# A change to a kernel

A Trainium2 kernel in raw Bass. Each change is traced through the code before it is run; then its result is given, and at the end why.

## The inputs

From the reference program:

~~~python
kernel_name = 'mk_prb_d2_jaxref_r8_2739e7'
~~~

The reference program's inputs, by name, type and shape:

~~~text
L0_attn_hidden_states: float32 [4, 512, 256]
L0_attn_w_qkv: float32 [768, 256]
L0_attn_b_qkv: float32 [768]
L0_attn_w_out: float32 [256, 256]
L0_attn_b_out: float32 [256]
L0_ffn_gate_weight: float32 [16, 256]
L0_ffn_w_gate: float32 [16, 256, 176]
L0_ffn_w_up: float32 [16, 256, 176]
L0_ffn_w_down: float32 [16, 176, 256]
L0_ffn_ws_gate: float32 [256, 352]
L0_ffn_ws_up: float32 [256, 352]
L0_ffn_ws_down: float32 [352, 256]
L1_attn_w_qkv: float32 [384, 256]
L1_attn_b_qkv: float32 [384]
L1_attn_w_out: float32 [256, 256]
L1_attn_b_out: float32 [256]
L1_ffn_W1: float32 [7, 256, 256]
L1_ffn_Wg: float32 [7, 256, 256]
L1_ffn_W2: float32 [7, 256, 256]
L1_ffn_Ws1: float32 [256, 256]
L1_ffn_Wsg: float32 [256, 256]
L1_ffn_Ws2: float32 [256, 256]
L1_ffn_gate_w: float32 [256, 7]
L1_ffn_gate_b: float32 [7]
L1_ffn_biases: float32 [7]
~~~

## The kernel

This version passes the check below. Parts that the changes do not touch are left out, as marked.

~~~python
import concourse.bass as bass
from concourse import mybir
from contextlib import ExitStack
P = 128
B, S, H = 4, 512, 256
T = B * S
TT = T // P
KH = H // P
QT = S // P
E0, TOP0, F0, FS0 = 16, 4, 176, 352
E1, TOP1, F1 = 7, 3, 256
NE, TOP, F = (E0, E1), (TOP0, TOP1), (F0, F1)
# ... lines 13 to 19 stand in the diff
WE0 = WR0 + 2 * 2 * F0 + H
WE1 = KH * 2 * WD
NCH1 = (E1 + 1) * KH
NFS0, NFS1 = 3, F1 // P
NG, R, HD = 8, 4, 8
EPS = 1e-5
AW0 = KH * 3 * H + KH * H + KH * E0
AW1 = KH * (H + 2 * NG * HD) + KH * H + KH * (E1 + 1)
NSELQ = 2 * 4 * P
# ... lines 29 to 35 stand in the diff
    f32, f32r = mybir.dt.float32, mybir.dt.float32r
    ALU, ACT, AX = mybir.AluOpType, mybir.ActivationFunctionType, mybir.AxisListType
    ctx = ExitStack()
    with ctx:
        i32, u32 = mybir.dt.int32, mybir.dt.uint32
        def place(name, col, shape, dt=f32):
# ... lines 42 to 48 stand in the diff
        st = place("st", SM + 1368, [P, TT, 6])
        mv = place("mv", SM + 1464, [P, TT, 2])
        zero = place("zero", SM + 1496, [P, 2])
        rs = place("rs", SM + 1504, [P, 8, TT])
        lg = place("lg", SM + 1632, [P, TT, E0])
        pr = place("pr", SM + 1888, [P, TT, E0])
# ... lines 55 to 72 stand in the diff
                      "tmp": [TT, k, e], "scan0": [25, e], "scan1": [25, e], "base": [TT, e], "cmpb": [2 * NPAIR[l] * e]}
            return {n: place(f"{n}_{l}", cols[n], [P] + s, u32 if n == "i8" else f32) for n, s in shapes.items()}
# ... lines 75 to 91 stand in the diff
        sgb = [place(f"sgb{l}", a + 3080, [P, 2, F1]) for l, (a, c) in enumerate(two)]
        hb = [place(f"hb{l}", a + 3592, [P, 2, F1]) for l, (a, c) in enumerate(two)]
        hbh = [place(f"hbh{l}", c, [P, 2, 2 * KH, P], f32r) for l, (a, c) in enumerate(two)]
        hbl = [place(f"hbl{l}", c + 1024, [P, 2, 2 * KH, P], f32r) for l, (a, c) in enumerate(two)]
        yb = [place(f"yb{l}", c + 2048, [P, 2, 2, H]) for l, (a, c) in enumerate(two)]
        yg = [place(f"yg{l}", M, [P, B, TOP[l], QT, H]) for l in range(2)]
        shared = (work0 + 4608, M + 12288)
        hs_hi = [place(f"hs_hi{l}", c, [P, 4, S], f32r) for l, c in enumerate(shared)]
        hs_lo = [place(f"hs_lo{l}", c + 2048, [P, 4, S], f32r) for l, c in enumerate(shared)]
        sgs = [place(f"sgs{l}", c + 4096, [P, 2, S]) for l, c in enumerate(shared)]
        hhs = [place(f"hhs{l}", c + 5120, [P, 2, S]) for l, c in enumerate(shared)]
        psum = ctx.enter_context(nc.psum_tensor("psum", [P, 8, 512], f32))
# ... lines 104 to 106 left out
        head_rows = const[:, CF0 - R:CF0]
        before, ones = const[:, CF0:CF0 + P], const[:, CF0 + P:CF0 + 2 * P]
# ... lines 109 to 116 stand in the diff
        def carve(tensor):
# ... lines 118 to 137 left out
        (w0_hi, w0_lo), _ = attention_weights(0, AW0, 3 * H, E0)
# ... lines 139 to 145 left out
        p_hi, p_lo = tr(QT, S), tr(QT, S)
        c_hi, c_lo = tr(KH, S), tr(KH, S)
        vt = tf(KH, S)
        prob = tf(QT, S)
        sm = tf(4, QT)
        work_r1, work_f1 = place("work_r1", M, [P, 13824], f32r), place("work_f1", M + 14848, [P, 7760])
        tr, tf = carve(work_r1), carve(work_f1)
        qc_hi, qc_lo = tr(KH, S), tr(KH, S)
        kc_hi, kc_lo = tr(S), tr(S)
        qs = [tr(S) for _ in range(2)]
        qm = [tr(S) for _ in range(2)]
# ... lines 157 to 166 left out
        s_x, s_c = [sem(f"s_xin{b}") for b in range(B)], sem("s_c")
        s_lt, s_lx, s_zero, s_nm = (sem(n) for n in ("s_lt", "s_lx", "s_zero", "s_nm"))
        s_raw, s_split, s_wh = sem("s_raw"), sem("s_split"), sem("s_wh")
# ... lines 170 to 175 left out
        a_cx, a_ch, a_cl, a_o, a_y = (sem(n) for n in ("a_cx", "a_ch", "a_cl", "a_o", "a_y"))
        f_gu, f_s, f_h, f_hi, f_lo, f_dn, f_y = (sem(n) for n in ("f_gu", "f_s", "f_h", "f_hi", "f_lo", "f_dn", "f_y"))
        s_out = sem("s_out")
        m_mask, m_pre, m_tot, m_slot = (sem(n) for n in ("m_mask", "m_pre", "m_tot", "m_slot"))
# ... lines 180 to 187 stand in the diff
        m_th, m_hh, m_hl, m_d, m_y = (sem(n) for n in ("m_th", "m_hh", "m_hl", "m_d", "m_y"))
        m_yg, m_fin = [sem(f"m_yg{b}") for b in range(B)], sem("m_fin")
        def pairs(l, n):
            return n + l * NPAIR[0]
        def pairs_by_two(l, step, n):
            return step * (n + l * (NPAIR[0] // 2))
        def tiles(l, n):
            return n + l * B * NFS0
        def batches(l, n):
            return n + l * B
        def layers(l, n):
            return n + l
# ... lines 200 to 206 stand in the diff
        b_km = sem("b_km")
        b_pv, b_ot, b_ox, b_rc, b_on, b_nt = (sem(n) for n in ("b_pv", "b_ot", "b_ox", "b_rc", "b_on", "b_nt"))
        b_nh, b_nl, b_o, b_y = (sem(n) for n in ("b_nh", "b_nl", "b_o", "b_y"))
# ... lines 210 to 220 stand in the diff
            return 2 * k + b if layer == 1 and b < 2 else 2 * b + k
# ... lines 222 to 231 left out
        @block.sync
# ... lines 233 to 242 stand in the diff
                n = ROWS[l] // PAD
                sp.dma_start(xg[l].rearrange("(n p) h -> n p h", p=PAD),
# ... lines 245 to 255 stand in the diff
                    sp.wait_ge(m_tx, pairs(l, j - 1))
# ... lines 257 to 311 stand in the diff
        def _(pool):
# ... lines 313 to 315 left out
            def high(o, i):
                return nc.gpsimd.tensor_tensor(o, i, zero[:, 0:1].broadcast_to([P, i.shape[1]]), ALU.add)
            def root(layer, b):
                pool.wait_ge(s_ve, layer * B + b + 1)
                nc.gpsimd.tensor_tensor(rs[:, 2, b * QT:(b + 1) * QT], rs[:, 0, b * QT:(b + 1) * QT],
                                        zero[:, 1:2].broadcast_to([P, QT]), ALU.pow).then_inc(s_rt, 1)
# ... lines 322 to 327 left out
            def dispatch(l, n):
# ... lines 329 to 332 left out
                    pool.wait_ge(s_xn, (l + 1) * TT)
# ... lines 334 to 341 stand in the diff
                                             xn[l][:, t, :], None).then_inc(m_scat, 16)
            def results(l, j):
# ... lines 344 to 381 stand in the diff
                    ins = nc.gpsimd.tensor_tensor(km[g % 4][:, r, :], ks, head_rows[:, r:r + 1].broadcast_to([P, S]),
                                                  ALU.mult)
                ins.then_inc(b_km, 1)
            def chunk(n):
# ... lines 386 to 392 stand in the diff
                    if b == 0 and g == 1:
                        add_bias(1)
                    u = b * NG + g - 12
                    if 0 <= u < TT:
                        for i in range(TOP1):
                            dispatch(1, u * TOP1 + i)
# ... lines 399 to 409 stand in the diff
                nc.tensor.matmul(o, w_hi, x_hi, start=first, stop=False)
                nc.tensor.matmul(o, w_hi, x_lo, start=False, stop=False)
                return nc.tensor.matmul(o, w_lo, x_hi, start=False, stop=last)
# ... lines 413 to 432 left out
            def to_tokens(bank, y_hi, y_lo, w_hi, w_lo, first, last):
                for t in range(QT):
                    tok = slice(t * P, (t + 1) * P)
                    ins = mm3(psum[:, bank + t // 2, (t % 2) * H:(t % 2 + 1) * H], y_hi[:, tok], y_lo[:, tok],
                              w_hi, w_lo, first and t % 2 == 0, last and t % 2 == 1)
                return ins
# ... lines 439 to 443 left out
            def shared_up(l, j, nf):
# ... lines 445 to 447 left out
                tok = slice(k * S, (k + 1) * S)
# ... lines 449 to 455 stand in the diff
                k, f = j // nf, j % nf
# ... lines 457 to 463 stand in the diff
                if j >= 1:
                    pe.wait_ge(m_xl, pairs(l, j))
# ... lines 466 to 514 left out
            def experts_ready(l, j):
# ... lines 516 to 526 stand in the diff
                offs = {}
# ... lines 528 to 606 left out
            pe.wait_ge(s_lc, 1)
# ... lines 608 to 614 stand in the diff
            project0(0, 4, 0, 0)
# ... lines 616 to 758 left out
            project(0, 0, psum[:, 2, :])
# ... lines 760 to 765 stand in the diff
            pe.wait_ge(b_ks, 1)
# ... lines 767 to 805 left out
        def _(act):
            def copy(o, i):
                return nc.scalar.copy(o, i)
# ... lines 809 to 823 left out
            def shared(l, nf):
                for j in range(B * nf):
                    act.wait_ge(f_gu, tiles(l, j + 1))
                    nc.scalar.activation(sgs[l][:, j % 2, :], psum[:, j % 2, :], ACT.Silu).then_inc(f_s, 1)
# ... lines 828 to 835 stand in the diff
                    act.wait_ge(m_u, pairs(l, j - 1))
                copy(xbh[l][:, j % 2].rearrange("p c t -> p (c t)"), psum[:, 4, :]).then_inc(m_xh, 1)
# ... lines 838 to 843 left out
            def hidden_high(l, j):
                act.wait_ge(m_th, pairs(l, j + 1))
                if j >= 2:
                    act.wait_ge(m_d, pairs(l, j - 1))
                copy(hbh[l][:, j % 2].rearrange("p c t -> p (c t)"), psum[:, 5, :]).then_inc(m_hh, 1)
            def pair_out(l, j):
# ... lines 850 to 856 stand in the diff
                    if j + 1 < NPAIR[l]:
                        pair_high(l, j + 1)
                    if j < NPAIR[l]:
                        pair_silu(l, j)
                    if 0 <= j - 1 < NPAIR[l]:
                        hidden_high(l, j - 1)
                    if j >= 2:
                        pair_out(l, j - 2)
                    weights(j)
            for b in range(B):
                normalised(0, b)
                if b >= 1:
# ... lines 869 to 875 stand in the diff
                    nc.scalar.activation(qk_hi[:, n, :], psum[:, o0 + n, :], ACT.Identity, bias=bq0[:, n:n + 1]).then_inc(a_hi, 1)
# ... lines 877 to 884 left out
            def attention0(b, last):
# ... lines 886 to 896 left out
                for c in range(KH):
                    act.wait_ge(a_cx, b * 2 + (c + 1))
                    copy(c_hi[:, c, :], psum[:, c, :]).then_inc(a_ch, 1)
                if not last:
                    values_by_key0(b + 1)
# ... lines 902 to 908 stand in the diff
            shared(0, NFS0)
# ... lines 910 to 923 left out
            act.wait_ge(m_scat, scattered(0, 16 * TT * TOP0))
# ... lines 925 to 936 stand in the diff
                    nc.scalar.activation(qc_hi[:, n, :], o, ACT.Identity, bias=bq1[:, n:n + 1]).then_inc(b_hi, 1)
                else:
                    nc.scalar.activation(kv[:], o, ACT.Identity, bias=bq1[:, 2:3]).then_inc(b_kv, 1)
# ... lines 940 to 953 left out
            def stage(b, s, last):
# ... lines 955 to 958 left out
                for t in range(QT):
# ... lines 960 to 976 left out
                    elif stacks:
# ... lines 978 to 981 left out
                        if t == 2 and following and s in (NG - 3, NG - 2):
# ... lines 983 to 988 stand in the diff
            normalised(1, B - 2)
# ... lines 990 to 1009 left out
                    stage(b, s, False)
# ... lines 1011 to 1024 stand in the diff
                b, k = n // KH, n % KH
                copy(on_hi[:, k, b * S:(b + 1) * S], psum[:, n, :]).then_inc(b_nh, 1)
# ... lines 1027 to 1035 left out
        def _(dve):
# ... lines 1037 to 1051 left out
            def root(layer, b):
                tiles = slice(b * QT, (b + 1) * QT)
                ve, r0, t1, rstd = (rs[:, i, tiles] for i in (0, 2, 3, 4))
                dve.wait_ge(s_rt, layer * B + b + 1)
                then(v.tensor_tensor(t1, r0, r0, ALU.mult))
                then(v.tensor_tensor(t1, t1, ve, ALU.mult))
                then(v.tensor_scalar(t1, t1, -0.5, 1.5, ALU.mult, ALU.add))
                then(v.tensor_tensor(rstd, r0, t1, ALU.mult))
                v.scalar_tensor_tensor(out=rs[:, 7, tiles], in0=mv[:, tiles, 0], scalar=-1.0, in1=rstd,
                                       op0=ALU.mult, op1=ALU.mult).then_inc(s_nm, 1)
# ... lines 1062 to 1079 left out
            def note(ins):
                done[0] += 1
                ins.then_inc(s_dve, 1)
            def noted():
                dve.wait_ge(s_dve, done[0])
# ... lines 1085 to 1090 left out
            def mask_steps(l):
                e, k, q = NE[l], TOP[l], rt[l]
                p, r8, m8, i8, fi, oh, mask = pr[:, :, 0:e], q["r8"], q["m8"], q["i8"], q["fi"], q["oh"], q["mask"]
# ... lines 1094 to 1128 left out
            def place_totals(l, bank):
                e, q = NE[l], rt[l]
                note(v.memset(q["scan0"][:], 0.0))
                note(v.memset(q["scan1"][:], 0.0))
                noted()
                dve.wait_ge(m_pre, layers(l, 1))
                note(v.tensor_copy(q["scan0"][:, 9:25, :], psum[:, bank, 256:256 + TT * e].rearrange("p (t e) -> p t e", e=e)))
                v.tensor_copy(q["base"][:], psum[:, bank, 0:TT * e].rearrange("p (t e) -> p t e", e=e)).then_inc(m_tot, 1)
                dve.wait_ge(m_tot, layers(l, 1))
            def slot_steps(l):
                e, k, q, nb = NE[l], TOP[l], rt[l], 2 * NPAIR[l]
                p, fi, oh, tmp, base = pr[:, :, 0:e], q["fi"], q["oh"], q["tmp"], q["base"]
# ... lines 1141 to 1205 left out
                v.tensor_scalar(eid[0:1, 0:nb], small[0:1, 0:nb], -1.0, float((WE0, WE1)[l]),
                                ALU.add, ALU.mult).then_inc(m_slot, 1)
                dve.wait_ge(m_slot, layers(l, 1))
# ... lines 1209 to 1214 stand in the diff
                    dve.wait_ge(f_s, tiles(l, j + 1))
                    v.tensor_tensor(hhs[l][:, j % 2, :], sgs[l][:, j % 2, :], psum[:, 2 + j % 2, :], ALU.mult).then_inc(f_h, 1)
                    if j % nf == 0 and j:
                        add_shared(j // nf - 1)
                    between(j, 0)
                    dve.wait_ge(f_hi, tiles(l, j + 1))
                    v.tensor_tensor(hs_lo[l][:, j % 4, :], hhs[l][:, j % 2, :], hs_hi[l][:, j % 4, :].bitcast(f32),
                                    ALU.subtract).then_inc(f_lo, 1)
                    between(j, 1)
# ... lines 1224 to 1232 stand in the diff
                                xbh[l][:, j % 2].rearrange("p c t -> p (c t)").bitcast(f32), ALU.subtract).then_inc(m_xl, 1)
            def pair_hidden(l, j):
                dve.wait_ge(m_sg, pairs(l, j + 1))
# ... lines 1236 to 1240 left out
                v.tensor_tensor(hb[l][:, :, 0:F[l]], sgb[l][:, :, 0:F[l]], g[:, :, F[l]:2 * F[l]], ALU.mult).then_inc(m_h, 1)
            def hidden_low(l, j):
# ... lines 1243 to 1258 stand in the diff
                    if j + 1 < NPAIR[l]:
                        pair_index(l, j + 1)
                        pair_low(l, j + 1)
                    if j < NPAIR[l]:
# ... lines 1263 to 1282 stand in the diff
                    v.scalar_tensor_tensor(out=qk_lo[:, n, :], in0=psum[:, o0 + n, :], scalar=bq0[:, n:n + 1],
                                           in1=qk_hi[:, n, :].bitcast(f32), op0=ALU.add, op1=ALU.subtract).then_inc(a_lo, 1)
# ... lines 1285 to 1289 left out
            low_parts(0, 0)
# ... lines 1291 to 1297 stand in the diff
            take_logits(0, E0)
# ... lines 1299 to 1311 stand in the diff
            for _ in to_slots:
                pass
# ... lines 1314 to 1320 stand in the diff
                    v.tensor_tensor(v_lo[:, 2 * c:2 * c + 2, :], psum[:, 6 + c, :].rearrange("p (t h) -> p t h", h=H),
                                    v_hi[:, 2 * c:2 * c + 2, :].bitcast(f32), ALU.subtract).then_inc(a_vl, 1)
# ... lines 1323 to 1350 left out
            dve.wait_ge(m_pad, 1)
# ... lines 1352 to 1370 stand in the diff
                if b >= 2:
# ... lines 1372 to 1458 left out
            for n in range(2 * B):
                dve.wait_ge(b_nh, n + 1)
                b, k = n // KH, n % KH
                v.tensor_tensor(on_lo[:, k, b * S:(b + 1) * S], psum[:, n, :], on_hi[:, k, b * S:(b + 1) * S].bitcast(f32),
                                ALU.subtract).then_inc(b_nl, 1)
            dve.wait_ge(s_xb, 2)
            for b in range(B):
# ... lines 1466 to 1476 stand in the diff
    from concourse.bass_utils import run_bass_kernel_spmd
# ... lines 1478 to 1483 left out
    aw0 = np.concatenate([halves(a["L0_ffn_gate_weight"].T), halves(a["L0_attn_w_qkv"].T),
                          halves(a["L0_attn_w_out"].T)], 1)
    gate1 = np.concatenate([a["L1_ffn_gate_w"], zeros(H, 1)], 1)
    aw1 = np.concatenate([halves(gate1), halves(a["L1_attn_w_qkv"].T), halves(a["L1_attn_w_out"].T)], 1)
    def shared(gate, up, down):
        n = gate.shape[1]
        pad = -n % P
        gate, up = (np.concatenate([w, zeros(H, pad)], 1) for w in (gate, up))
        down = np.concatenate([down, zeros(pad, H)], 0)
        return np.concatenate([np.concatenate([halves(gate[:, f:f + P]), halves(up[:, f:f + P]), down[f:f + P]], 1)
                               for f in range(0, n + pad, P)], 0)
# ... lines 1495 to 1519 left out
    const = zeros(P, CF)
# ... lines 1521 to 1526 left out
    const[:, CF0 + 2 * P:CF0 + 2 * P + 16] = np.arange(16)
# ... lines 1528 to 1535 stand in the diff
        const[:, P + 1 + E0 * E0 + e * E1:P + 1 + E0 * E0 + e * E1 + e] = 1.0
# ... lines 1537 to 1552 left out
~~~

## The check

Each version is built for the chip and then run in the instruction-level simulator with its race detector on. The run must end, and the outputs must be finite and agree with the reference within bounds. A version can fail by a data race, a semaphore race, a deadlock, NaN or inf, wrong values, a read of memory that it has not written, or a refusal by the build. The simulator fills memory that was never written with NaN and refuses most reads of bytes that still belong to an earlier tile. The race detector takes semaphore waits and drains, with what follows from them, as order. Queue order serves between TensorE's matmuls and transposes, except in the row-tile case below; on another engine it does not order a compute instruction's write after an earlier compute instruction's read, whatever the distance. It also counts as data races, when nothing orders them, two engines on one PSUM bank and 32-partition quadrant, reads included; two matmuls from different row tiles of one tiling mode into one bank and quadrant; and two Pool instructions in which different Q7 cores both read or both write the same 16 partitions, the cores being counted from each operand's start partition. A wait on an engine's compute instruction covers its earlier compute instructions. Most reads of SBUF or PSUM bytes last written under another tensor's name are refused, padding included.

## Change 1, to the kernel above

~~~diff
--- before.py
+++ after.py
@@ -13,7 +13,7 @@
 NPAIR = tuple(-(-(T * k // P + e - 1) // 2) for e, k in zip(NE, TOP))
 PAD = 4 * P
 ROWS = tuple(-(-2 * n * P // PAD) * PAD for n in NPAIR)
-HX = H + 1
+HX = H + 2
 WD = 2 * KH * P + H
 WC = 2 * KH * P
 WR0 = 2 * 2 * F0 + 2 * H
@@ -29,7 +29,8 @@
 NSELK = 2 * NG * P
 NJ = T // P
 CF0 = P + 1 + E0 * E0 + E1 * E1 + R
-CF = CF0 + 2 * P + 16 + 80 + NJ + TT + 4
+CF = CF0 + 2 * P + 16 + 80 + NJ + TT + 4 + 1
+AWA = AW1 - KH * H
 SBUF0 = 16512
 BF = 6 + 3 + 2 * E1 + 2 * H
 def program(nc, x_in, aw0_in, aw1_in, sel_in, ws0_in, moe0_in, moe1_in, pad_in, const_in, bias_in, out):
@@ -42,7 +43,7 @@
             return nc.alloc_sbuf_tensor_at(name, shape, dt, offset=SBUF0 + 4 * col)
         def sem(name):
             return ctx.enter_context(nc.semaphore(name))
-        SM, M = 4096, 7168
+        SM, M = 4096, 6688
         x = place("x", 0, [P, TT, H])
         const = place("const", SM, [P, CF])
         bias = place("bias", SM + 832, [P, BF])
@@ -55,18 +56,20 @@
         slot = [place(f"slot{l}", SM + 2144 + 64 * l, [P, TT * TOP[l]], i32) for l in range(2)]
         wk = [place(f"wk{l}", SM + 2256 + 64 * l, [P, TT * TOP[l]]) for l in range(2)]
         eid = place("eid", SM + 2368, [P, 80], i32)
-        dest = place("dest", SM + 2448, [P, 4, 2], i32)
-        small = place("small", SM + 2456, [P, 80])
-        xt0, xn0, aw0, work0 = M + 2976, M + 11168, M + 15280, M + 19440
-        buf0, stg0 = M + 34816, M + 42048
-        hole1, hole2, hole3 = M + 13824, M + 22608, M + 45376
-        xn1, xt1, aw1, raw1 = M + 23040, M + 27152, M + 35344, M + 41008
+        dest = place("dest", SM + 2448, [P, 8, 2], i32)
+        share = place("share", SM + 2464, [P, 8, 2])
+        small = place("small", SM + 2480, [P, 80])
+        xt0, xn0, aw0, work0 = M + 2960, M + 11152, M + 15280, M + 19440
+        stg0, buf0 = M + 34816, M + 38464
+        xn1, xt1, aw1, on1 = M + 20528, M + 24656, M + 34912, M + 40576
+        rt1 = on1 + 2048
         xt_hi = [place(f"xt_hi{l}", c, [P, KH, T], f32r) for l, c in enumerate((xt0, xt1))]
         xt_lo = [place(f"xt_lo{l}", c + 4096, [P, KH, T], f32r) for l, c in enumerate((xt0, xt1))]
         xn = [place(f"xn{l}", c, [P, TT, HX]) for l, c in enumerate((xn0, xn1))]
         awr = [place("aw0", aw0, [P, 2 * AW0], f32r), place("aw1", aw1, [P, 2 * AW1 + NSELQ + NSELK], f32r)]
-        raw = [place("raw0", stg0, [P, AW0]), place("raw1", raw1, [P, AW1 + NSELQ + NSELK])]
-        on = place("on", raw1, [P, TT, H])
+        raw0, raw_sel = place("raw0", stg0, [P, AW0]), place("raw_sel", on1, [P, NSELQ + NSELK])
+        raw1 = [place("raw1_a", buf0 + 7176, [P, AWA]), place("raw1_b", aw1 + 2 * AW1, [P, AW1 - AWA])]
+        on = place("on", on1, [P, TT, H])
         def areas(l, cols):
             e, k = NE[l], TOP[l]
             shapes = {"r8": [TT, 8], "m8": [TT, 8], "i8": [TT, 8], "fi": [TT, k], "oh": [TT, k, e], "mask": [TT, e],
@@ -75,17 +78,18 @@
         rt = [areas(0, {"r8": buf0, "m8": buf0 + 128, "i8": buf0 + 256, "fi": buf0 + 384, "oh": buf0 + 448,
                         "mask": buf0 + 1472, "tmp": buf0 + 1728, "scan0": buf0 + 2752, "scan1": buf0 + 3152,
                         "base": buf0 + 3552, "cmpb": buf0 + 3808}),
-              areas(1, {"r8": hole1, "m8": hole1 + 128, "i8": hole1 + 256, "fi": hole1 + 384, "oh": hole1 + 432,
-                        "mask": hole1 + 768, "tmp": hole3, "scan0": hole2, "scan1": hole2 + 176,
-                        "base": hole1 + 880, "cmpb": hole1})]
+              areas(1, {"r8": rt1, "m8": rt1 + 128, "i8": rt1 + 256, "fi": rt1 + 384, "oh": rt1 + 432,
+                        "mask": rt1 + 768, "tmp": rt1 + 992, "scan0": rt1 + 1328, "scan1": rt1 + 1504,
+                        "base": rt1 + 880, "cmpb": rt1})]
         wexp = [place("wexp0", M, [P, E0 * WE0], f32r), place("wexp1", M, [P, E1 * WE1], f32r)]
         ws_raw = place("ws_raw", M, [P, NFS0, WD])
-        wsh = [place("wsh0", work0, [P, NFS0, 2, WD], f32r), place("wsh1", aw1 + 2 * AW1, [P, NFS1, 2, WD], f32r)]
+        w_shared = [[place(f"wsh0_{f}", work0 + 2 * WD * f, [P, 2, WD], f32r) for f in range(NFS0)],
+                    [place(f"wsh1_{f}", c, [P, 2, WD], f32r) for f, c in enumerate((xt1 + 8192, on1 + 4104))]]
         stage0 = place("stage0", stg0, [P, 3, WR0])
-        stage1 = [place(f"stage1_{i}", c, [P, 2, WD]) for i, c in enumerate((aw1 + 2 * AW1 + 2 * WD, M + 24576))]
-        on_hi = place("on_hi", M + 18960, [P, KH, T], f32r)
-        on_lo = place("on_lo", M + 23056, [P, KH, T], f32r)
-        two = ((buf0, buf0 + 4104), (raw1, M + 21504))
+        stage1 = place("stage1", aw1 + 2 * AW1, [P, 4, WD])
+        on_hi = place("on_hi", xt1 - 8192, [P, KH, T], f32r)
+        on_lo = place("on_lo", xt1 - 4096, [P, KH, T], f32r)
+        two = ((buf0, buf0 + 4104), (on1, M + 21504))
         xb = [place(f"xb{l}", a, [P, 2, 2, HX]) for l, (a, c) in enumerate(two)]
         xbh = [place(f"xbh{l}", a + 1032, [P, 2, 2 * KH, P], f32r) for l, (a, c) in enumerate(two)]
         xbl = [place(f"xbl{l}", a + 2056, [P, 2, 2 * KH, P], f32r) for l, (a, c) in enumerate(two)]
@@ -109,8 +113,9 @@
         numbers = const[:, CF0 + 2 * P:CF0 + 2 * P + 16]
         blocks = const[:, CF0 + 2 * P + 16:CF0 + 2 * P + 96]
         fills = const[:, CF0 + 2 * P + 96:CF0 + 2 * P + 96 + NJ]
-        token = const[:, CF - 4 - TT:CF - 4]
-        choice = const[:, CF - 4:CF]
+        token = const[:, CF - 5 - TT:CF - 5]
+        choice = const[:, CF - 5:CF - 1]
+        upper = const[:, CF - 1:CF]
         bq0, bq1 = bias[:, 0:6], bias[:, 6:9]
         gate_b, route_b = bias[:, 9:9 + E1], bias[:, 9 + E1:9 + 2 * E1]
         bo = [bias[:, BF - (2 - i) * H:BF - (1 - i) * H] for i in range(2)]
@@ -180,8 +185,7 @@
         m_init, m_dc, m_scat = sem("m_init"), sem("m_dc"), sem("m_scat")
         m_ws, m_wsh, m_wsl = sem("m_ws"), sem("m_wsh"), sem("m_wsl")
         w_raw, w_hi, w_pool = [sem(f"w_raw{i}") for i in range(3)], sem("w_hi"), sem("w_pool")
-        w_stack, w_dve = sem("w_stack"), sem("w_dve")
-        m_raw, m_whi, m_wlo = [sem(f"m_raw{i}") for i in range(2)], sem("m_whi"), sem("m_wlo")
+        m_raw, m_whi, m_wlo, m_ps = [sem(f"m_raw{i}") for i in range(4)], sem("m_whi"), sem("m_wlo"), sem("m_ps")
         m_xb, m_st = ([sem(f"{n}{i}") for i in range(2)] for n in ("m_xb", "m_st"))
         m_ix, m_tx, m_xh, m_xl = (sem(n) for n in ("m_ix", "m_tx", "m_xh", "m_xl"))
         m_u, m_sg, m_h, m_pad = sem("m_u"), sem("m_sg"), sem("m_h"), sem("m_pad")
@@ -200,7 +204,9 @@
         def scattered(l, n):
             return n + l * 16 * TT * TOP0
         def choices(l, n):
-            return n + l * TOP0
+            return 2 * (n + l * TOP0)
+        def sums(l, b):
+            return b if l == 0 else 2 * B + b
         b_pj, b_kv, b_hi, b_lo, b_vt, b_va = (sem(n) for n in ("b_pj", "b_kv", "b_hi", "b_lo", "b_vt", "b_va"))
         b_sq, b_qs, b_sk, b_ks, b_sn, b_mx = (sem(n) for n in ("b_sq", "b_qs", "b_sk", "b_ks", "b_sn", "b_mx"))
         b_m1, b_m2, b_mt, b_qm, b_st, b_ex = (sem(n) for n in ("b_m1", "b_m2", "b_mt", "b_qm", "b_st", "b_ex"))
@@ -210,11 +216,7 @@
         xg = [nc.dram_tensor(f"xg{l}", (ROWS[l], HX), f32, kind="Internal").ap() for l in range(2)]
         yk = [nc.dram_tensor(f"yk{l}", (TOP[l] * T + PAD, H), f32, kind="Internal").ap() for l in range(2)]
         block = ctx.enter_context(nc.Block())
-        SPLIT_A0, SPLIT_A1 = 1, 2
-        DVE_LOW = (7, 9, 11, 13, 15)
-        def low_counts(e):
-            on_dve = len([n for n in DVE_LOW if n <= e])
-            return e + 1 - on_dve, on_dve
+        SPLIT_A0, SPLIT_A1 = 1, 3
         def expert0(e):
             return wexp[0][:, e * WE0:(e + 1) * WE0]
         def xt_bank(layer, b, k):
@@ -233,10 +235,10 @@
         def _(sp):
             for b in range(B):
                 sp.dma_start(x[:, b * QT:(b + 1) * QT, :],
-                             x_in[b * S:(b + 1) * S, :].rearrange("(t p) h -> p t h", p=P)).then_inc(s_x[b], 16)
+                             x_in[b * S:(b + 1) * S, :].rearrange("(p t) h -> p t h", t=QT)).then_inc(s_x[b], 16)
             sp.dma_start(const[:], const_in).then_inc(s_c, 16)
             sp.dma_start(bias[:], bias_in).then_inc(s_c, 16)
-            sp.dma_start(raw[0][:], aw0_in).then_inc(s_raw, 16)
+            sp.dma_start(raw0[:], aw0_in).then_inc(s_raw, 16)
             sp.dma_start(ws_raw[:], ws0_in.rearrange("(f p) c -> p f c", p=P)).then_inc(m_ws, 16)
             sp.wait_ge(s_split, SPLIT_A0)
             for l in range(2):
@@ -245,11 +247,7 @@
                              pad_in[l * PAD:(l + 1) * PAD, :].unsqueeze(0).broadcast_to([n, PAD, HX])).then_inc(m_init, 16)
             def load_expert(e):
                 if e >= 3:
-                    pool, vector = low_counts(e - 3)
-                    sp.wait_ge(w_pool, pool)
-                    sp.wait_ge(w_stack, e - 2)
-                    if vector:
-                        sp.wait_ge(w_dve, vector)
+                    sp.wait_ge(w_pool, e - 2)
                 sp.dma_start(stage0[:, e % 3, :], moe0_in[e * P:(e + 1) * P, :]).then_inc(w_raw[e % 3], 16)
             def load_pair(l, j):
                 if j >= 2:
@@ -257,55 +255,61 @@
                     sp.wait_ge(m_ix, pairs(l, j - 1))
                 sp.dma_start(xb[l][:, j % 2], xg[l][j * 2 * P:(j + 1) * 2 * P, :].rearrange("(n p) h -> p n h", p=P)
                              ).then_inc(m_xb[j % 2], 16)
-            def load_results(l):
-                for i in range(2):
-                    sp.wait_ge(m_st[i], pairs_by_two(l, 32, len(range(i, NPAIR[l], 2))))
-                for b in range(B):
-                    for k in range(TOP[l]):
-                        r = k * T + b * S
-                        sp.dma_start(yg[l][:, b, k], yk[l][r:r + S, :].rearrange("(t p) h -> p t h", p=P)
-                                     ).then_inc(m_yg[b], 16)
-            for e in range(6):
+            def load_results(l, b, k):
+                r = k * T + b * S
+                sp.dma_start(yg[l][:, b, k], yk[l][r:r + S, :].rearrange("(p t) h -> p t h", t=QT)).then_inc(m_yg[b], 16)
+            for e in range(4):
                 load_expert(e)
             sp.wait_ge(m_scat, scattered(0, 16 * TT * TOP0))
             load_pair(0, 0)
             load_pair(0, 1)
-            for e in range(6, 10):
+            for e in range(4, 10):
                 load_expert(e)
+            more = {3: (10, 11), 4: (12,), 5: (13, 14), 6: (15,)}
             for j in range(2, NPAIR[0]):
                 load_pair(0, j)
-                for e in (2 * j + 6, 2 * j + 7):
-                    if e < E0:
-                        load_expert(e)
-            load_results(0)
-            sp.dma_start(raw[1][:, 0:AW1], aw1_in).then_inc(s_raw, 16)
-            sp.dma_start(raw[1][:, AW1:AW1 + NSELQ + NSELK], sel_in).then_inc(s_raw, 16)
+                for e in more.get(j, ()):
+                    load_expert(e)
+                if j == 12:
+                    sp.wait_ge(w_pool, E0)
+                    sp.dma_start(raw1[0][:], aw1_in[:, 0:AWA]).then_inc(s_raw, 16)
+                    sp.dma_start(raw1[1][:], aw1_in[:, AWA:AW1]).then_inc(s_raw, 16)
+            for i in range(2):
+                sp.wait_ge(m_st[i], pairs_by_two(0, 32, NPAIR[0] // 2))
+            for b in range(B):
+                load_results(0, b, 0)
+                load_results(0, b, 1)
+                if b == 1:
+                    sp.dma_start(raw_sel[:], sel_in).then_inc(s_raw, 16)
             def load_weights(n):
                 if n == 0:
                     sp.wait_ge(b_sq, B * NG)
                     sp.wait_ge(b_sk, B * NG)
-                if n >= 2:
-                    sp.wait_ge(m_wlo, n - 1)
-                if n == 8:
-                    sp.wait_ge(b_o, B)
-                sp.dma_start(stage1[n // 8][:, n % 2, :], moe1_in[n * P:(n + 1) * P, :]).then_inc(m_raw[n % 2], 16)
-            load_weights(0)
-            load_weights(1)
+                if n >= 4:
+                    sp.wait_ge(m_wlo, n - 3)
+                sp.dma_start(stage1[:, n % 4, :], moe1_in[n * P:(n + 1) * P, :]).then_inc(m_raw[n % 4], 16)
+            for n in range(4):
+                load_weights(n)
             sp.wait_ge(m_scat, scattered(1, 16 * TT * TOP1))
             sp.wait_ge(b_nt, 2 * B)
             load_pair(1, 0)
             load_pair(1, 1)
-            for n in range(2, 8):
+            for n in range(4, 10):
                 load_weights(n)
             for j in range(2, NPAIR[1]):
                 load_pair(1, j)
-                for n in (2 * j + 4, 2 * j + 5):
+                for n in (2 * j + 6, 2 * j + 7):
                     if n < NCH1:
                         load_weights(n)
-            load_results(1)
-            for b in range(B):
+            for i in range(2):
+                sp.wait_ge(m_st[i], pairs_by_two(1, 32, len(range(i, NPAIR[1], 2))))
+            for b in range(B):
+                for k in range(TOP1):
+                    load_results(1, b, k)
+            for b in range(B):
+                sp.wait_ge(f_y, batches(1, b + 1))
                 sp.wait_ge(m_fin, b + 1)
-                sp.dma_start(out[b * S:(b + 1) * S, :].rearrange("(t p) h -> p t h", p=P),
+                sp.dma_start(out[b * S:(b + 1) * S, :].rearrange("(p t) h -> p t h", t=QT),
                              x[:, b * QT:(b + 1) * QT, :]).then_inc(s_out, 16)
             sp.wait_ge(s_out, 16 * B)
         @block.gpsimd
@@ -334,8 +338,10 @@
                 if t == 0:
                     if k:
                         pool.wait_ge(m_scat, scattered(l, 16 * TT * k))
-                    nc.gpsimd.tensor_tensor(xn[l][:, :, H:HX].rearrange("p t o -> p (t o)"), token,
-                                            choice[:, k:k + 1].broadcast_to([P, TT]), ALU.add).then_inc(m_dc, 1)
+                    def column(n):
+                        return xn[l][:, :, H + n:H + n + 1].rearrange("p t o -> p (t o)")
+                    nc.gpsimd.tensor_tensor(column(0), token, choice[:, k:k + 1].broadcast_to([P, TT]), ALU.add).then_inc(m_dc, 1)
+                    high(column(1), wk[l][:].rearrange("p (t k) -> p t k", k=TOP[l])[:, :, k]).then_inc(m_dc, 1)
                     pool.wait_ge(m_dc, choices(l, k + 1))
                 at = t * TOP[l] + k
                 nc.gpsimd.indirect_dma_start(xg[l], bass.IndirectOffsetOnAxis(ap=slot[l][:, at:at + 1], axis=0),
@@ -344,38 +350,45 @@
                 pool.wait_ge(m_ix, pairs(l, j + 1))
                 pool.wait_ge(m_y, pairs(l, j + 1))
                 for i in range(2):
-                    nc.gpsimd.indirect_dma_start(yk[l], bass.IndirectOffsetOnAxis(ap=dest[:, j % 4, i:i + 1], axis=0),
+                    nc.gpsimd.indirect_dma_start(yk[l], bass.IndirectOffsetOnAxis(ap=dest[:, j % 8, i:i + 1], axis=0),
                                                  yb[l][:, j % 2, i, :], None).then_inc(m_st[j % 2], 16)
             def low_expert(e):
                 w, r = expert0(e), stage0[:, e % 3, :]
                 pool.wait_ge(w_hi, e + 1)
+                down = slice(WR0 - H, WR0)
+                nc.gpsimd.tensor_tensor(w[:, down], r[:, down], w[:, down].bitcast(f32), ALU.subtract)
                 nc.gpsimd.tensor_tensor(w[:, WR0:WE0], r[:, 0:WE0 - WR0], w[:, 0:WE0 - WR0].bitcast(f32),
                                         ALU.subtract).then_inc(w_pool, 1)
+            def add_results(l, b):
+                pool.wait_ge(m_yg[b], 16 * (TOP[l] + l * TOP0))
+                for k in (0, 2) if l == 0 else (1,):
+                    nc.gpsimd.tensor_tensor(yg[l][:, b, k], yg[l][:, b, k], yg[l][:, b, k + 1], ALU.add).then_inc(m_ps, 1)
+            for f in range(NFS0):
+                pool.wait_ge(m_wsh, f + 1)
+                nc.gpsimd.tensor_tensor(w_shared[0][f][:, 1, :], ws_raw[:, f, :], w_shared[0][f][:, 0, :].bitcast(f32),
+                                        ALU.subtract).then_inc(m_wsl, 1)
             pool.wait_ge(s_c, 32)
             add_bias(0)
-            for f in range(NFS0):
-                pool.wait_ge(m_wsh, f + 1)
-                nc.gpsimd.tensor_tensor(wsh[0][:, f, 1, :], ws_raw[:, f, :], wsh[0][:, f, 0, :].bitcast(f32),
-                                        ALU.subtract).then_inc(m_wsl, 1)
             low_expert(0)
             for n in range(TT * TOP0):
                 dispatch(0, n)
-            for e in range(1, 9):
-                if e not in DVE_LOW:
+            for e in range(1, 13):
+                low_expert(e)
+            more = {0: (13,), 1: (14, 15)}
+            for j in range(NPAIR[0]):
+                results(0, j)
+                for e in more.get(j, ()):
                     low_expert(e)
-            for j in range(NPAIR[0]):
-                for e in (2 * j + 9, 2 * j + 10):
-                    if e < E0 and e not in DVE_LOW:
-                        low_expert(e)
-                results(0, j)
-            pool.wait_ge(s_raw, 3 * 16)
-            high(awr[1][:, 0:AW1], raw[1][:, 0:AW1]).then_inc(s_wh, 1)
-            pool.wait_ge(s_wh, 2)
-            high(awr[1][:, 2 * AW1:2 * AW1 + NSELQ + NSELK], raw[1][:, AW1:AW1 + NSELQ + NSELK])
-            nc.gpsimd.tensor_tensor(awr[1][:, AW1:2 * AW1], raw[1][:, 0:AW1], awr[1][:, 0:AW1].bitcast(f32),
-                                    ALU.subtract).then_inc(s_split, 1)
-            for b in range(B):
-                root(1, b)
+                if j == 16:
+                    for i, c in enumerate((slice(0, AWA), slice(AWA, AW1))):
+                        pool.wait_ge(s_wh, 2 + i)
+                        nc.gpsimd.tensor_tensor(awr[1][:, AW1 + c.start:AW1 + c.stop], raw1[i][:],
+                                                awr[1][:, c].bitcast(f32), ALU.subtract).then_inc(s_split, 1)
+            for b in range(B):
+                add_results(0, b)
+                if b:
+                    root(1, b - 1)
+            root(1, B - 1)
             def key_copies(b, g):
                 pool.wait_ge(b_ks, b * NG + (g + 1))
                 for r in range(R):
@@ -386,7 +399,7 @@
                 if n < E1 * KH:
                     w = wexp[1][:, n * 2 * WD:(n + 1) * 2 * WD]
                     return w[:, 0:WD], w[:, WD:2 * WD]
-                return wsh[1][:, n - E1 * KH, 0, :], wsh[1][:, n - E1 * KH, 1, :]
+                return w_shared[1][n - E1 * KH][:, 0, :], w_shared[1][n - E1 * KH][:, 1, :]
             for b in range(B):
                 for g in range(NG):
                     key_copies(b, g)
@@ -399,11 +412,13 @@
             for n in range(NCH1):
                 w_high, w_low = chunk(n)
                 pool.wait_ge(m_whi, n + 1)
-                nc.gpsimd.tensor_tensor(w_low, stage1[n // 8][:, n % 2, :], w_high.bitcast(f32), ALU.subtract).then_inc(m_wlo, 1)
+                nc.gpsimd.tensor_tensor(w_low, stage1[:, n % 4, :], w_high.bitcast(f32), ALU.subtract).then_inc(m_wlo, 1)
                 if n >= 12:
                     results(1, n - 12)
             for j in range(NCH1 - 12, NPAIR[1]):
                 results(1, j)
+            for b in range(B):
+                add_results(1, b)
         @block.tensor
         def _(pe):
             def mm3(o, w_hi, w_lo, x_hi, x_lo, first, last):
@@ -449,7 +464,7 @@
                 for c in range(2):
                     for i in range(KH):
                         col = slice((c * KH + i) * P, (c * KH + i + 1) * P)
-                        ins = mm3(psum[:, 2 * c + j % 2, :], wsh[l][:, f, 0, col], wsh[l][:, f, 1, col],
+                        ins = mm3(psum[:, 2 * c + j % 2, :], w_shared[l][f][:, 0, col], w_shared[l][f][:, 1, col],
                                   xt_hi[l][:, i, tok], xt_lo[l][:, i, tok], i == 0, i == KH - 1)
                 ins.then_inc(f_gu, 1)
             def shared_down(l, j, nf):
@@ -457,7 +472,7 @@
                 pe.wait_ge(f_lo, tiles(l, j + 1))
                 if k >= 1 and f == 0:
                     pe.wait_ge(f_y, batches(l, k))
-                to_tokens(6, hs_hi[l][:, j % 4, :], hs_lo[l][:, j % 4, :], wsh[l][:, f, 0, WC:WD], wsh[l][:, f, 1, WC:WD],
+                to_tokens(6, hs_hi[l][:, j % 4, :], hs_lo[l][:, j % 4, :], w_shared[l][f][:, 0, WC:WD], w_shared[l][f][:, 1, WC:WD],
                           f == 0, f == nf - 1).then_inc(f_dn, 1)
             def pair_t(l, j):
                 pe.wait_ge(m_xb[j % 2], pairs_by_two(l, 16, j // 2 + 1))
@@ -516,11 +531,7 @@
                 for e in (2 * j, 2 * j + 1):
                     if e < NE[l]:
                         if l == 0:
-                            pool, vector = low_counts(e)
-                            pe.wait_ge(w_pool, pool)
-                            pe.wait_ge(w_stack, e + 1)
-                            if vector:
-                                pe.wait_ge(w_dve, vector)
+                            pe.wait_ge(w_pool, e + 1)
                         else:
                             pe.wait_ge(m_wlo, KH * (e + 1))
             def routed(l, banks_free):
@@ -608,7 +619,7 @@
             for j in range(B * NFS0):
                 if j + 2 < B * NFS0:
                     shared_up(0, j + 2, NFS0)
-                if j == 8:
+                if j == 6:
                     prefix(0, 4)
                 shared_down(0, j, NFS0)
             pe.wait_ge(f_h, tiles(0, B * NFS0))
@@ -760,6 +771,7 @@
             pe.wait_ge(s_xl, 2 * B + 4)
             project(1, 0, psum[:, 1, :])
             pe.wait_ge(b_lo, 1)
+            pe.wait_ge(s_wh, 4)
             stack_k(0)
             pe.wait_ge(b_kv, 1)
             values_by_key(psum[:, 3, :])
@@ -828,8 +840,10 @@
                     act.wait_ge(f_h, tiles(l, j + 1))
                     copy(hs_hi[l][:, j % 4, :], hhs[l][:, j % 2, :]).then_inc(f_hi, 1)
             def high_expert(e):
+                w, r = expert0(e), stage0[:, e % 3, :]
                 act.wait_ge(w_raw[e % 3], 16 * (e // 3 + 1))
-                copy(expert0(e)[:, 0:WR0], stage0[:, e % 3, :]).then_inc(w_hi, 1)
+                copy(w[:, 0:WR0 - H], r[:, 0:WR0 - H])
+                nc.scalar.activation(w[:, WR0 - H:WR0], r[:, WR0 - H:WR0], ACT.Identity, scale=upper).then_inc(w_hi, 1)
             def pair_high(l, j):
                 act.wait_ge(m_tx, pairs(l, j + 1))
                 if j >= 2:
@@ -850,7 +864,11 @@
                 act.wait_ge(m_d, pairs(l, j + 1))
                 if j >= 2:
                     act.wait_ge(m_st[j % 2], pairs_by_two(l, 32, j // 2))
-                copy(yb[l][:, j % 2].rearrange("p n h -> p (n h)"), psum[:, 6, :]).then_inc(m_y, 1)
+                act.wait_ge(m_ix, pairs(l, j + 1))
+                for i in range(2):
+                    ins = nc.scalar.activation(yb[l][:, j % 2, i, :], psum[:, 6, i * H:(i + 1) * H], ACT.Identity,
+                                               scale=share[:, j % 8, i:i + 1])
+                ins.then_inc(m_y, 1)
             def routed(l, weights):
                 pair_high(l, 0)
                 for j in range(NPAIR[l] + 2):
@@ -869,7 +887,7 @@
                     high_parts(0, b - 1)
                 if b == 2:
                     act.wait_ge(s_raw, 16)
-                    copy(awr[0][:, 0:AW0], raw[0][:]).then_inc(s_wh, 1)
+                    copy(awr[0][:, 0:AW0], raw0[:]).then_inc(s_wh, 1)
             def projections(b1, o0):
                 for n in range(4):
                     act.wait_ge(a_pj, b1 * 6 + (n + 1))
@@ -902,7 +920,7 @@
             high_parts(0, B - 1)
             act.wait_ge(m_ws, 16)
             for f in range(NFS0):
-                copy(wsh[0][:, f, 0, :], ws_raw[:, f, :]).then_inc(m_wsh, 1)
+                copy(w_shared[0][f][:, 0, :], ws_raw[:, f, :]).then_inc(m_wsh, 1)
             for b in range(B):
                 logits(0, b, psum[:, 2 * b, :])
             gating_exp(E0, 1, TT)
@@ -925,12 +943,22 @@
             for e in range(5, 7):
                 high_expert(e)
             act.wait_ge(a_o, B)
-            high_expert(7)
+            for e in range(7, 9):
+                high_expert(e)
             def more_experts(j):
-                for e in (2 * j + 8, 2 * j + 9):
-                    if e < E0:
-                        high_expert(e)
+                for e in {0: (9, 10), 1: (11,), 2: (12, 13), 3: (14,), 4: (15,)}.get(j, ()):
+                    high_expert(e)
+                if j == 18:
+                    act.wait_ge(s_raw, 3 * 16)
+                    for i, c in enumerate((slice(0, AWA), slice(AWA, AW1))):
+                        copy(awr[1][:, c], raw1[i][:]).then_inc(s_wh, 1)
             routed(0, more_experts)
+            for i in range(2):
+                act.wait_ge(m_st[i], pairs_by_two(0, 32, NPAIR[0] // 2))
+            for b in range(B):
+                for k in (2, 3):
+                    r = k * T + b * S
+                    act.dma_start(yg[0][:, b, k], yk[0][r:r + S, :].rearrange("(p t) h -> p t h", t=QT)).then_inc(m_yg[b], 16)
             def compact(n, b1, o, at=None):
                 act.wait_ge(b_pj, b1 * 3 + ((n if at is None else at) + 1))
                 if n < 2:
@@ -983,6 +1011,8 @@
                             compact(s - (NG - 3), b + 1, psum[:, 0, :])
                 if last and s == NG:
                     outputs(b, s - 1)
+            act.wait_ge(s_raw, 4 * 16)
+            copy(awr[1][:, 2 * AW1:2 * AW1 + NSELQ + NSELK], raw_sel[:]).then_inc(s_wh, 1)
             normalised(1, 0)
             normalised(1, 1)
             high_parts(1, 0)
@@ -1011,14 +1041,14 @@
             for s in range(2, NG + 1):
                 stage(B - 1, s, True)
             def weights_high(n):
-                act.wait_ge(m_raw[n % 2], 16 * (n // 2 + 1))
-                if n >= 12:
+                act.wait_ge(m_raw[n % 4], 16 * (n // 4 + 1))
+                if n >= 10:
                     act.wait_ge(b_o, B)
                 if n < E1 * KH:
                     o = wexp[1][:, n * 2 * WD:n * 2 * WD + WD]
                 else:
-                    o = wsh[1][:, n - E1 * KH, 0, :]
-                copy(o, stage1[n // 8][:, n % 2, :]).then_inc(m_whi, 1)
+                    o = w_shared[1][n - E1 * KH][:, 0, :]
+                copy(o, stage1[:, n % 4, :]).then_inc(m_whi, 1)
             act.wait_ge(m_scat, scattered(1, 16 * TT * TOP1))
             for n in range(2 * B):
                 act.wait_ge(b_nt, n + 1)
@@ -1209,6 +1239,7 @@
                 yield
             def shared(l, nf, between):
                 def add_shared(k):
+                    noted()
                     dve.wait_ge(f_dn, tiles(l, (k + 1) * nf))
                     add_to_tokens(slice(k * QT, (k + 1) * QT), 6).then_inc(f_y, 1)
                 for j in range(B * nf):
@@ -1224,9 +1255,10 @@
                 add_shared(B - 1)
             def pair_index(l, j):
                 dve.wait_ge(m_xb[j % 2], pairs_by_two(l, 16, j // 2 + 1))
-                if j >= 4:
-                    dve.wait_ge(m_st[j % 2], pairs_by_two(l, 32, j // 2 - 1))
-                v.tensor_copy(dest[:, j % 4, :], xb[l][:, j % 2, :, H:HX].rearrange("p n o -> p (n o)")).then_inc(m_ix, 1)
+                if j >= 8:
+                    dve.wait_ge(m_st[j % 2], pairs_by_two(l, 32, j // 2 - 3))
+                v.tensor_copy(dest[:, j % 8, :], xb[l][:, j % 2, :, H:H + 1].rearrange("p n o -> p (n o)"))
+                v.tensor_copy(share[:, j % 8, :], xb[l][:, j % 2, :, H + 1:HX].rearrange("p n o -> p (n o)")).then_inc(m_ix, 1)
             def pair_low(l, j):
                 dve.wait_ge(m_xh, pairs(l, j + 1))
                 v.tensor_tensor(xbl[l][:, j % 2].rearrange("p c t -> p (c t)"), psum[:, 4, :],
@@ -1243,16 +1275,7 @@
                 dve.wait_ge(m_hh, pairs(l, j + 1))
                 v.tensor_tensor(hbl[l][:, j % 2].rearrange("p c t -> p (c t)"), psum[:, 5, :],
                                 hbh[l][:, j % 2].rearrange("p c t -> p (c t)").bitcast(f32), ALU.subtract).then_inc(m_hl, 1)
-            def low_stack(e):
-                down = slice(WR0 - H, WR0)
-                dve.wait_ge(w_hi, e + 1)
-                v.tensor_tensor(expert0(e)[64:112, down], stage0[64:112, e % 3, down],
-                                expert0(e)[64:112, down].bitcast(f32), ALU.subtract).then_inc(w_stack, 1)
-            def low_expert(e):
-                w, r = expert0(e), stage0[:, e % 3, :]
-                dve.wait_ge(w_hi, e + 1)
-                v.tensor_tensor(w[:, WR0:WE0], r[:, 0:WE0 - WR0], w[:, 0:WE0 - WR0].bitcast(f32), ALU.subtract).then_inc(w_dve, 1)
-            def routed(l, weights):
+            def routed(l):
                 pair_index(l, 0)
                 pair_low(l, 0)
                 for j in range(NPAIR[l] + 1):
@@ -1263,20 +1286,13 @@
                         pair_hidden(l, j)
                     if j >= 1:
                         hidden_low(l, j - 1)
-                    weights(j)
             def combine(l, b):
-                dve.wait_ge(m_yg[b], 16 * (TOP[l] + l * TOP0))
-                for k in range(TOP[l]):
-                    if k:
-                        noted()
-                    for t in range(QT):
-                        n = (b * QT + t) * TOP[l] + k
-                        ins = v.scalar_tensor_tensor(out=x[:, b * QT + t, :], in0=yg[l][:, b, k, t, :], scalar=wk[l][:, n:n + 1],
-                                                     in1=x[:, b * QT + t, :], op0=ALU.mult, op1=ALU.add)
-                        if k < TOP[l] - 1 or l == 0:
-                            note(ins)
-                if l == 1:
-                    ins.then_inc(m_fin, 1)
+                dve.wait_ge(m_ps, sums(l, (b + 1) * (2 - l)))
+                for k in (0, 2 - l):
+                    noted()
+                    note(v.tensor_tensor(x[:, b * QT:(b + 1) * QT, :], x[:, b * QT:(b + 1) * QT, :], yg[l][:, b, k], ALU.add))
+                    yield
+                noted()
             def projections(b1, o0):
                 for n in range(4):
                     dve.wait_ge(a_hi, b1 * 4 + (n + 1))
@@ -1291,7 +1307,7 @@
             root(0, B - 1)
             low_parts(0, 1)
             dve.wait_ge(s_wh, 1)
-            v.tensor_tensor(awr[0][:, AW0:2 * AW0], raw[0][:], awr[0][:, 0:AW0].bitcast(f32),
+            v.tensor_tensor(awr[0][:, AW0:2 * AW0], raw0[:], awr[0][:, 0:AW0].bitcast(f32),
                             ALU.subtract).then_inc(s_split, 1)
             low_parts(0, 2)
             low_parts(0, B - 1)
@@ -1299,13 +1315,13 @@
             exponents(0)
             to_mask, to_slots = mask_steps(0), slot_steps(0)
             def routing0(j, half):
-                if j < 8:
+                if j < 6:
+                    for _ in range(4):
+                        next(to_mask, None)
+                if j == 7 and half == 0:
+                    place_totals(0, 4)
+                if j >= 7:
                     for _ in range(3):
-                        next(to_mask, None)
-                if j == 9 and half == 0:
-                    place_totals(0, 4)
-                if j >= 9:
-                    for _ in range(5):
                         next(to_slots, None)
             dve.wait_ge(s_xb, 1)
             shared(0, NFS0, routing0)
@@ -1314,7 +1330,6 @@
             dve.wait_ge(f_y, batches(0, B))
             dve.wait_ge(s_c, 32)
             projections(0, 0)
-            low_stack(0)
             def values_by_key0(b1):
                 for c in range(2):
                     dve.wait_ge(a_vh, b1 * 2 + (c + 1))
@@ -1352,19 +1367,11 @@
             with dve.Fori(0, B - 1) as b:
                 attention0(b, False)
             attention0(B - 1, True)
-            def more_experts(j):
-                for e in (2 * j + 5, 2 * j + 6):
-                    if e < E0:
-                        low_stack(e)
-                        if e in DVE_LOW:
-                            low_expert(e)
-            for e in range(1, 5):
-                low_stack(e)
-            routed(0, more_experts)
+            routed(0)
             dve.wait_ge(a_y, B + 1)
             for b in range(B):
-                combine(0, b)
-                noted()
+                for _ in combine(0, b):
+                    pass
                 moments(1, b)
                 if b >= 1:
                     root(1, b - 1)
@@ -1466,11 +1473,19 @@
                 dve.wait_ge(b_o, b + 1)
                 add_to_tokens(slice(b * QT, (b + 1) * QT), 2 * b).then_inc(b_y, 1)
             dve.wait_ge(b_y, B)
-            routed(1, lambda j: None)
-            shared(1, NFS1, lambda j, half: None)
-            dve.wait_ge(f_y, batches(1, B))
-            for b in range(B):
-                combine(1, b)
+            routed(1)
+            def all_results():
+                for b in range(B):
+                    for _ in combine(1, b):
+                        yield
+                    v.memset(rs[:, 7, b:b + 1], 0.0).then_inc(m_fin, 1)
+            to_tokens = all_results()
+            def add_results(j, half):
+                if j >= 3:
+                    next(to_tokens, None)
+            shared(1, NFS1, add_results)
+            for _ in to_tokens:
+                pass
 def kernel(**inputs):
     import numpy as np
     import concourse.bacc as bacc
@@ -1528,8 +1543,9 @@
     const[:, CF0 + 2 * P + 16:CF0 + 2 * P + 96] = np.arange(80)
     const[:, CF0 + 2 * P + 96:CF0 + 2 * P + 96 + NJ] = np.arange(NJ) * P
     const[:, CF0 + 2 * P + 96] = -1.0
-    const[:, CF - 4 - TT:CF - 4] = np.arange(TT) * P + np.arange(P)[:, None]
-    const[:, CF - 4:CF] = np.arange(4) * T
+    const[:, CF - 5 - TT:CF - 5] = np.arange(TT) // QT * S + np.arange(P)[:, None] * QT + np.arange(TT) % QT
+    const[:, CF - 5:CF - 1] = np.arange(4) * T
+    const[64:P, CF - 1] = 1.0
     for e in range(E0):
         const[:, P + 1 + e * E0:P + 1 + e * E0 + e] = 1.0
     for e in range(E1):
~~~

### Trace

1. The diff, in order.
   - HX becomes 258, so rows carry a token column and a weight column. CF grows by 1. AWA = 784. M becomes 6688.
   - `dest` and the new `share` have 8 slots. The areas after M are re-placed, and `raw1` is split. `w_shared` replaces `wsh`, and `stage1` has 4 slots.
   - Semaphores: `w_stack` and `w_dve` are removed, `m_ps` is added, `m_raw` has four, and `choices` is doubled.
   - SP: token order is now "(p t)". The expert and chunk schedules change, results are loaded per batch, and output waits on `f_y` and `m_fin`.
   - Pool: weight column, in-place stack low, `add_results`.
   - PE: `w_pool` waits, `prefix` at j == 6, `s_wh` 4.
   - ACT: `upper` scaling, scaled `yb`, loads of `yg`, copies of `aw1`.
   - DVE: `share` copy, shorter `routed`, `combine` as a generator interleaved into `shared(1)`.
   - Host: new token numbers, `upper` mask.

2. Small areas. CF0 = 438 and CF = 438+256+16+80+16+16+4+1 = 827, under 832. `dest` is 2448..2464, `share` 2464..2480, `small` 2480..2560, so it ends at 6656 under M = 6688. The partition has (229376-16512)/4 = 53216 columns, and `raw1_a` ends at 6688+38464+7176+784 = 53112. It fits by 416 bytes.

3. Does `stage0` still collide with `raw1_b` or `awr[1]`? `stage0` is M+34816..38464 and `raw1_b` is M+37504..38016. SP does `sp.wait_ge(w_pool, E0)` before the DMA, and ACT waits `s_raw` 48 before writing `awr[1]`. Pool's last stage reads precede both. This closes.

4. The selector copy by ACT writes M+37504..40576 and so covers `raw1_b`, which Pool reads at j == 16. ACT waits `s_raw` 64. SP issues `raw_sel` after the `m_st` waits, and those DMAs were issued by Pool after its subtraction. The link from that compute instruction to a later DMA is Pool issue order only, since nothing before the copy is printed as waiting on `s_split` for Pool's subtractions. It stays a possible fault, depending on how the detector treats a DMA's issuer.

5. Does `xn1` overlap the layer 1 work area? `work_f1` spans M+14848..22608 and `xn1` now starts at M+20528. The tail of 2080 columns lies over tiles 0 to 7, which are dispatched only from b = 1, g = 4. Whether the carve reaches the tail is decided in left-out lines 157 to 166. This is suspicious but not decidable here.

6. Expert stack. ACT writes `w[:, 960:1216]` scaled by `upper`, which is 0 below partition 64 and 1 from there. Pool then computes r - w in place. The lower rows become r rounded to f32r (the high part), and the upper rows become the low part. Pool's second op reads columns 0..960 only, so it does not meet the first. `w_pool` counts one per expert and `pe.wait_ge(w_pool, e + 1)` matches. The scale is a [P, 1] operand, legal for ScalarE.

7. `share` and `dest` reuse. At j = 8 DVE waits `m_st[0]` for 32*(4-3) = 32, so pair 0 is stored. ACT read `share` before `m_y`, which came before the store. At j = 39 the wait is 32*(19-3) = 512, sixteen odd pairs, the last being 31, which held slot 7. This closes.

8. Counts. `m_yg[b]` gets 2 loads from SP and 2 from ACT for layer 0, giving 64, then 48 more to reach 112 = 16*(3+4). `m_ps` gives 2 per batch in layer 0, 8 in all, then one per batch. `sums(1, b+1)` = 8+b+1. `choices` is 2*(k+1), then 2*(k+1+4). All agree. `w_raw` with more = 10..15 loads every expert once.

9. Deadlock: SP at j = 12 waits for all 16 low experts. Pool does 1..12 before results(0), 13 after pair 0, and 14 and 15 after pair 1. Pair 1 needs ACT through expert 13 at most, which ACT copies at j = 2. No cycle is seen.

10. The layer 1 tail on DVE. The removed lines are `shared(1, NFS1, lambda j, half: None)` and `dve.wait_ge(f_y, batches(1, B))` before `combine(1, b)`. Now `shared(1, NFS1, add_results)` resumes the generator for j >= 3. `add_shared(k)` does `noted()`, waits `f_dn`, and runs `add_to_tokens(slice(k * QT, (k + 1) * QT), 6).then_inc(f_y, 1)`, which writes x of batch k. It counts on `f_y`, not on `s_dve`.
    - j = 2: `add_shared(0)`, then `between(2, 0)` and `between(2, 1)` do nothing.
    - j = 3, half 0: waits `m_ps` 9, then `noted()`, then x[batch 0] += yg 0.
    - j = 3, half 1: `noted()`, second add to batch 0.
    - j = 4: `add_shared(1)` writes x[batch 1]. Then `between(4, 0)` resumes: final `noted()` of batch 0, memset with `m_fin`, wait `m_ps` 10, `noted()`, and `v.tensor_tensor(x[...batch 1...], x[...], yg[l][:, b, k], ALU.add)`.

11. Does any of those waits cover `add_shared(1)`? `done[0]` was last raised by the second add of batch 0 at (3, 1), issued before `add_shared(1)`, so both `noted()` calls are met by earlier instructions. `m_ps` comes from Pool, which waits only `m_yg`. The memset increments without waiting. DVE has no `f_y` wait here; only PE and SP have one. The added `noted()` in `add_shared` orders the opposite direction only.

12. The VectorE page of the Trainium skill states that the DRAIN does not make a same-engine read-after-write safe. The two adds read and write the same columns of x with no wait on the first one's semaphore. The memset between them is no wait. The same happens at j = 6 for batch 2, and again after the final `add_shared(B - 1)`. At (3, 0), batch 0, the waits since `add_shared(0)` are `f_hi` of tile 2 and `f_s` of tile 3; the printed lines show neither as following from it.

13. Could the left-out body of `add_to_tokens` close this? Its last instruction is the one carrying `f_y`, and callers elsewhere follow it with explicit waits, such as `dve.wait_ge(b_y, B)`. An inner wait cannot cover that last instruction.

14. Output. SP waits `f_y` and `m_fin`, and the memset follows a `noted()` on both adds, so the stores are ordered. This does not repair the order inside DVE.

15. Weighing. The unordered pair of DVE updates of x in layer 1 follows from program order alone and occurs on every schedule. The `xn1`/`work_f1` overlap and the Pool read of `raw1_b` are possible and would mostly show as races too. The forecast is a data race on x between `add_shared` and `combine(1, b)`.

Verdict before the run: it fails with a data race (chance of passing: 14 in 100).

### Result

The version failed with a data race.

~~~text
RaceCondition: Single-core race (core 0)
WRITE(aw1_73) without proper synchronization with prior op READ(raw1_b_77) which is Pool instruction #155, but this WRITE is only synchronized with Pool instructions through #123.
Prior Instruction I-873 :  PL TensorTensor wait:S[s_wh]>=3 out=[dt.float32r@aw1_73_set+2080:[[5664, 128], [1, 512]]] in=[dt.float32@raw1_b_77_set:[[512, 128], [1, 512]], dt.float32@aw1_73_set+784:[[5664, 128], [1, 512]]] op=AluOpType.subtract  update:S[s_split]++1
Current Instruction I-16014 : ACT TensorCopy wait:S[s_raw]>=64 out=[dt.float32r@aw1_73_set+2592:[[5664, 128], [1, 3072]]] in=[dt.float32@raw_sel_75_set:[[3072, 128], [1, 3072]]]  update:S[s_wh]++1
~~~

## Trying a fix

Step 4 found it: ACT I-16014's selector copy, offset 2592, covers `raw1_b`, read by Pool I-873 (#155); its waits reach Pool only through #123. It needs the second `s_split`, count `SPLIT_A1`. Step 12's missing wait on `f_y` is mended too, for batches 0 and 1.

~~~diff
--- before.py
+++ after.py
@@ -1013,4 +1013,5 @@
                     outputs(b, s - 1)
             act.wait_ge(s_raw, 4 * 16)
+            act.wait_ge(s_split, SPLIT_A1)
             copy(awr[1][:, 2 * AW1:2 * AW1 + NSELQ + NSELK], raw_sel[:]).then_inc(s_wh, 1)
             normalised(1, 0)
@@ -1483,4 +1484,5 @@
             def add_results(j, half):
                 if j >= 3:
+                    dve.wait_ge(f_y, batches(1, j // NFS1))
                     next(to_tokens, None)
             shared(1, NFS1, add_results)
~~~

DVE's split and Pool's two make 3, and Pool needs only earlier ACT copies, so the first wait cannot lock. The second asks for 1, 2, 2, 3, 3 layer 1 sums at j = 3 to 7, each already issued by then. Batch 2 is combined before its shared sum, which `noted()` orders. The main risk is a hidden fault, such as `xn1` over the tail of `work_f1`. Chance of passing: 72 in 100.

The patched version failed with a data race.

~~~text
RaceCondition: Single-core race (core 0)
WRITE(xn1_71) without proper synchronization with prior op READ(work_f1_142) which is Pool instruction #266, but this WRITE is only synchronized with Pool instructions through #262.
Prior Instruction I-1144 :  PL TensorTensor out=[dt.float32r@work_r1_141_set+6656:[[13824, 128], [1, 512]]] in=[dt.float32@work_f1_142_set+6192:[[7760, 128], [1, 512]], dt.float32@const_50_set+437:[[827, 128], [0, 512]]] op=AluOpType.mult  update:S[b_km]++1
Current Instruction I-1148 :  PL TensorTensor wait:S[s_xn]>=32 out=[dt.float32@xn1_71_set+256:[[4128, 128], [258, 16]]] in=[dt.float32@const_50_set+806:[[827, 128], [1, 16]], dt.float32@const_50_set+822:[[827, 128], [0, 16]]] op=AluOpType.add  update:S[m_dc]++1
~~~

### A second try, on top of the first

The first fault is gone, and another that it hid now shows. Current I-1148, Pool's token column at b = 1, g = 4, writes `xn1` (M + 20528 to 24656) over what Pool #266, prior I-1144, reads: `work_f1` columns 6192 to 6704, M + 21040 to 21552. The write is ordered only through #262. Change 1 moved `xn1` under the end of `work_f1`, M + 22608, as step 5 feared. A wait would not save rows still awaiting dispatch, so `xn1` is to start at M + 22608. Then `xt1` is M + 26736 to 34928, `aw1` moves 16 to 34928, and its 5664 columns put `on1` at 40592. The first layer 1 shared weight loses its gap and takes the start of `aw1`, since chunk 14 is written after `b_o`.

~~~diff
--- before.py
+++ after.py
@@ -62,5 +62,5 @@
         xt0, xn0, aw0, work0 = M + 2960, M + 11152, M + 15280, M + 19440
         stg0, buf0 = M + 34816, M + 38464
-        xn1, xt1, aw1, on1 = M + 20528, M + 24656, M + 34912, M + 40576
+        xn1, xt1, aw1, on1 = M + 22608, M + 26736, M + 34928, M + 40592
         rt1 = on1 + 2048
         xt_hi = [place(f"xt_hi{l}", c, [P, KH, T], f32r) for l, c in enumerate((xt0, xt1))]
@@ -85,5 +85,5 @@
         ws_raw = place("ws_raw", M, [P, NFS0, WD])
         w_shared = [[place(f"wsh0_{f}", work0 + 2 * WD * f, [P, 2, WD], f32r) for f in range(NFS0)],
-                    [place(f"wsh1_{f}", c, [P, 2, WD], f32r) for f, c in enumerate((xt1 + 8192, on1 + 4104))]]
+                    [place(f"wsh1_{f}", c, [P, 2, WD], f32r) for f, c in enumerate((aw1, on1 + 4104))]]
         stage0 = place("stage0", stg0, [P, 3, WR0])
         stage1 = place("stage1", aw1 + 2 * AW1, [P, 4, WD])
~~~

`xn1` now meets `work_f1` only end to end. The last area ends at M + 46232, below 46528. `on_hi` and `on_lo` follow `xt1` and are written after the scatters. Among the new overlaps, `xt1` takes 112 columns of `stage0`, whose Pool readers precede `m_ps`, and `wsh1_0` takes 1536 of 2592 `aw1` columns after `b_o`. Left-out waits on the shifted areas, or a further hidden race, remain the risk. Chance of passing: 70 in 100.

The patched version passed the check.

The run confirms both placements and the `s_split` wait under the check; the patched version was not run on a chip. The patch cures both faults and gives up only the separate gap of `wsh1_0`, whose chunk already waited for `b_o`. The `f_y` wait was never tested alone, so the race on `x` is not proven by a run. That a wait would not save the rows rests on left-out lines saying when `xn1` is written. The second try's M + 46232 is the end of `wsh1_1`, not of the last area: `raw1_a` ends at M + 46424, still below 46528.

## Why change 1 failed

A DMA's semaphore does not cover earlier compute on its issuing engine that the engine has neither waited for nor drained; the Trainium skill's GPSIMD page agrees that cores may run ahead of each other. Before, Pool made the selector copy itself, from a separate area. A late read on a chip is unlikely, with 23 pairs of results between. The second fault's rule is lifetime: two areas live together need disjoint columns. `xn1` formerly began at M + 23040, past `work_f1`.

The trace in hindsight. The ranked cause was not the one that the run reported. Step 4 had the real pair and the missing `s_split` wait, but step 15 put it below the DVE race on `x`.

Step 12 is false in "The same happens at j = 6 for batch 2, and again after the final `add_shared(B - 1)`". Batch 2's adds come at (5, 0) and (5, 1), before `add_shared(2)`. Batch 3's come at (6, 0) and (6, 1), before `add_shared(3)`.

Step 5 rightly suspected the overlap that the second run reported, but its "tiles 0 to 7" is short: 2080 - 8 * 258 = 16 columns of tile 8 as well. Step 4's "those DMAs were issued by Pool after its subtraction" holds only for pairs 17 to 39; `results(0, j)` up to j = 16 comes before it.

The race of steps 10 and 11 on batch 1 follows from the printed order, but no run reported it: the first try already added the `f_y` wait. The patched version has neither that race nor the overlap of step 5.

To carry over. When a change puts a staging buffer inside a region that is later overwritten, look for a wait that covers the last compute read: on its own semaphore, or on that of a later compute instruction of the same engine. A wait on DMAs that the reading engine issued afterwards does not stand in for it, unless that engine had waited for the read or drained before issuing them. When areas are re-placed, compare each new range with every area that is live at the same time: an overlap there needs a move, since no wait can keep both contents.
